# A change to a kernel

A Trainium2 kernel in raw Bass. Each change is traced through the code before it is run; then its result is given, and at the end why.

## The inputs

The reference program's inputs, by name, type and shape:

~~~text
x: float32 [16, 128, 128]
ctx_1024: float32 [16, 77, 128]
fside_BxSxS2_0: float32 [16, 128, 77]
mask_BxSxS2_ik1: int32 [16, 128, 77]
mask_BxS2_bf0: bool [16, 77]
mask_BxS2_bk0: bool [16, 77]
g_xattn: float32 [4]
g_ffn: float32 [4]
L0_xattn_wq_k: float32 [128, 128]
L0_xattn_wq_b: float32 [128]
L0_xattn_wk_k: float32 [128, 128]
L0_xattn_wk_b: float32 [128]
L0_xattn_wv_k: float32 [128, 128]
L0_xattn_wv_b: float32 [128]
L0_xattn_wo_k: float32 [128, 128]
L0_xattn_wo_b: float32 [128]
L0_ffn_gate_w: float32 [8, 128]
L0_ffn_w1: float32 [8, 128, 128]
L0_ffn_w2: float32 [8, 128, 128]
L1_xattn_Wq: float32 [128, 128]
L1_xattn_bq: float32 [128]
L1_xattn_Wk: float32 [128, 128]
L1_xattn_bk: float32 [128]
L1_xattn_Wv: float32 [128, 128]
L1_xattn_bv: float32 [128]
L1_xattn_Wo: float32 [128, 128]
L1_xattn_bo: float32 [128]
L1_ffn_router_w: float32 [8, 128]
L1_ffn_router_b: float32 [8]
L1_ffn_w1: float32 [8, 128, 512]
L1_ffn_b1: float32 [8, 512]
L1_ffn_w2: float32 [8, 512, 128]
L1_ffn_b2: float32 [8, 128]
L1_ffn_gamma: float32 [128]
L1_ffn_beta: float32 [128]
L2_xattn_Wq: float32 [128, 1024]
L2_xattn_bq: float32 [1024]
L2_xattn_Wk: float32 [128, 1024]
L2_xattn_bk: float32 [1024]
L2_xattn_Wv: float32 [128, 1024]
L2_xattn_bv: float32 [1024]
L2_xattn_Wo: float32 [1024, 128]
L2_xattn_bo: float32 [128]
L2_ffn_w1: float32 [512, 128]
L2_ffn_b1: float32 [512]
L2_ffn_w2: float32 [128, 512]
L2_ffn_b2: float32 [128]
L3_xattn_ln_g: float32 [128]
L3_xattn_ln_b: float32 [128]
L3_xattn_Wq: float32 [128, 512]
L3_xattn_Wkv: float32 [128, 1024]
L3_xattn_Wo: float32 [512, 128]
L3_ffn_Wr: float32 [128, 8]
L3_ffn_W1: float32 [8, 128, 512]
L3_ffn_b1: float32 [8, 512]
L3_ffn_W2: float32 [8, 512, 128]
L3_ffn_b2: float32 [8, 128]
~~~

## The kernel

This version passes the check below. Parts that the changes do not touch are left out, as marked.

~~~python
from contextlib import ExitStack
import concourse.bass as bass
from concourse import mybir
F32 = mybir.dt.float32
BF16 = mybir.dt.bfloat16
F16 = mybir.dt.float16
FP8 = mybir.dt.float8e4
U8 = mybir.dt.uint8
I32 = mybir.dt.int32
ALU = mybir.AluOpType
ACT = mybir.ActivationFunctionType
AXX = mybir.AxisListType.X
NB, S, D, K2 = 16, 128, 128, 77
EPS = 1e-5
NEG1 = -1.0e30
NEG3 = -3.3e38
CAP = 256
THR = 0.9
C_L0BQ, C_L0BK, C_L1BQ, C_L1BK, C_L1FB1, C_L2BQ, C_L2BK, C_L2FB1, C_L3FB1, C_LNG, C_LNB = (
    0, 1, 2, 3, 4, 8, 16, 24, 28, 60, 61)
NCOLS = 62
R_L2FB2, R_L0BV, R_L0BO, R_L1BV, R_L1BO, R_L1FB2, R_L2BV, R_L2BO, R_L3FB2 = (
    128 * i for i in (0, 1, 2, 3, 4, 5, 6, 14, 15))
NROWS = 128 * 23
KF_ID, KF_HM, KF_VM, KF_TRI, KF_IOTA, KF_MH, KF_J, KF_I, KF_E = 0, 128, 144, 152, 216, 224, 228, 243, 258
NKF = 266
KB_ID, KB_NEG, KB_ONE, KB_SEL, KB_M8, KB_T8, KB_LT, KB_EB = 0, 128, 512, 640, 1256, 1384, 1512, 1640
NKB = 1648
ROW = 258
FULL = 2048
NFIX, NDYN = 8, 15
NBLK = NFIX + NDYN
NWD = 5
NROW = 8 * FULL + 128 * NDYN
OUTSIDE = 1 << 20
NPAD = 11
WROW = 1028
INS = [
    ("kf", (128, NKF), F32), ("kb", (128, NKB), BF16), ("cols", (128, NCOLS), F32), ("rows", (92, 32), F32),
    ("gates", (128, 8), F32), ("gb", (128, 256), F32), ("mrow", (1, 2 * NB * K2), U8),
    ("x", (128, NB, D), F32), ("ctxT", (128, NB * K2), F32), ("fside", (128, NB, K2), F32),
    ("mask", (128, NB, K2), I32), ("w0", (128, 4, 128), F32), ("w1", (128, 4, 128), F32),
# ... lines 43 to 50 left out
HEADS = (16, 16, 16, 8)
BLOCKS = (1, 1, 8, 4)
HALVES = (2, 2, 2, 1)
SCALE = (1.0, 8 ** -0.5, 0.125, 0.125)
BIAS_V = (R_L0BV, R_L1BV, R_L2BV, None)
BIAS_O = (R_L0BO, R_L1BO, R_L2BO, None)
BIAS_Q = (None, C_L1BQ, C_L2BQ, None)
BIAS_K = (C_L0BK, C_L1BK, C_L2BK, None)
PREP_LEAD = 5
NP = 3
# ... lines 61 to 74 left out
        both = [("down0", g, 0), ("down0", g, 1)]
# ... lines 76 to 87 left out
def schedule():
    atts = [("A", l, b, h) for l in range(4) for b in range(NB) for h in range(HALVES[l])]
    place = {a[1:]: i for i, a in enumerate(atts)}
    beside = {0: [], 18: [("mrow",)], 21: [("vmask",)], 25: [("fprep",)]}
    for l in range(4):
        for p in range(8):
# ... lines 94 to 112 left out
    def ended(item, t):
        return item in start and start[item] + len(stages_of(item)) <= t
    def begun(item, lead, t):
        return item in start and start[item] + lead <= t
# ... lines 117 to 145 left out
    def add(item, t):
        start[item] = t
        for k, s in enumerate(stages_of(item)):
            rank = (0 if k == 1 else 1) if item[0] == "A" else 2
            for one in s if isinstance(s, list) else [s]:
                if one is not None:
                    plan.setdefault(t + k, []).append((rank, one if isinstance(one, tuple) else (one, *item)))
# ... lines 153 to 165 left out
def cuts(n, most):
    return [(a, min(most, n - a)) for a in range(0, n, most)]
# ... lines 168 to 185 left out
        self.at, self.nth, self.bank = {}, {}, {}
        counts, fills, outs, turn = {}, [0] * 4, [0] * 4, 0
        def take(key, n_outs):
            nonlocal turn
            i = turn % 4
            turn += 1
            before = outs[i]
            fills[i] += 1
            outs[i] += n_outs
            self.bank[key] = (i, fills[i], before, outs[i])
# ... lines 196 to 218 left out
            for k, s in enumerate(ring):
                self.slot[s] = (k % n, ring[k - n] if k >= n else None)
    def before(self, a, b):
        assert self.at[a] < self.at[b], (a, b)
        return a
def build(nc, I, out, disp):
    T = Tables()
    plan, nth = T.plan, T.nth
    ctx = ExitStack()
    with ctx:
        def sb(name, shape, dt=F32):
            return ctx.enter_context(nc.sbuf_tensor(name, shape, dt))
        def sem(name):
            return ctx.enter_context(nc.semaphore(name))
        kf = sb("kf_s", [128, NKF])
        kb = sb("kb_s", [128, NKB], BF16)
        cols = sb("cols_s", [128, NCOLS])
        l0bqs = sb("l0bqs", [128, 1])
        rows = sb("rows_s", [92, 32])
        rtmp = sb("rtmp", [92, 2, 32])
        r16 = sb("r16", [4, 32], F16)
        rsplit = sb("rsplit", [92, 3, 32], BF16)
        rows3 = sb("rows3", [3, NROWS], BF16)
        gates = sb("gates_s", [128, 8])
        gt = sb("gt", [128, 8])
        gb = sb("gb_s", [128, 2, 128])
        gbs = sb("gbs", [128, 2, 128])
        mrow = sb("mrow_s", [1, 2, NB * K2], BF16)
        X = sb("X", [128, NB, D])
        ctxT = sb("ctxT_s", [128, NB * K2 + 4])
        R1 = sb("R1", [128, 4096])
        fside = R1[:, 0:1232].rearrange("p (b k) -> p b k", b=NB)
        maski = R1[:, 1232:2464].bitcast(I32).rearrange("p (b k) -> p b k", b=NB)
        nm = R1[:, 2464:3080].bitcast(BF16).rearrange("p (b k) -> p b k", b=NB)
        W1E = R1[:, :].rearrange("p (e f) -> p e f", e=8)
        R2 = sb("R2", [128, 4096])
        f0w1 = R2[:, 0:1024].rearrange("p (e f) -> p e f", e=8)
        f0w2 = R2[:, 1024:2048].rearrange("p (e f) -> p e f", e=8)
        w0 = R2[:, 2048:2560].rearrange("p (a n) -> p a n", a=4)
        w1 = R2[:, 2560:3072].rearrange("p (a n) -> p a n", a=4)
        f1w1 = R2[:, 3072:3584]
        f1w2 = R2[:, 3584:4096].rearrange("p (a n) -> p a n", a=4)
        W2E = R2[:, :].rearrange("p (e n) -> p e n", e=8)
        w0h = sb("w0h", [64, 2, 128])
        w1h = sb("w1h", [64, 2, 128])
        R3 = sb("R3", [128, 4608])
        w2 = R3[:, 0:3072].rearrange("p (a n) -> p a n", a=3)
        w2o = R3[:, 3072:4096].rearrange("p (a n) -> p a n", a=8)
        f2w1 = R3[:, 4096:4608]
        ST = R3[:, 0:NB * ROW].rearrange("p (t n) -> p t n", t=NB)
        STid = R3[:, 0:NB * ROW].bitcast(I32).rearrange("p (t n) -> p t n", t=NB)
        f2w2 = sb("f2w2_s", [128, 4, 128])
        f2w2q = sb("f2w2q", [128, 4, 128], FP8)
        w3q = sb("w3q_s", [128, 512])
        w3kv = sb("w3kv_s", [128, 1024])
        w3o = sb("w3o_s", [128, 4, 128])
        gate0 = sb("gate0_s", [128, 8])
        wr3 = sb("wr3_s", [128, 8])
        qT = sb("qT", [128, 2, 8, 256])
        XB = qT[:, :, :, :].rearrange("p i a n -> p (i a n)")[:, 0:8 * ROW].rearrange("p (s n) -> p s n", s=8)
        XBid = qT[:, :, :, :].rearrange("p i a n -> p (i a n)")[:, 0:8 * ROW].bitcast(I32).rearrange(
            "p (s n) -> p s n", s=8)
        kT = sb("kT", [128, 2464])
        KD = [v.rearrange("p (j b a k) -> p j b a k", j=8, b=2, a=2) for v in (kT[:, :], R1[:, 0:2464])]
        KM = kT[:, :].rearrange("p (s h k) -> p s h k", s=2, h=16)
        V = sb("V", [128, 2, 2, 1024])
        WD = [V[:, :, :, :].rearrange("p s b n -> p (s b n)")[:, WROW * i:WROW * i + WROW] for i in range(3)]
        WD += [kT[:, WROW * i:WROW * i + WROW] for i in range(2)]
        VB = V[:, :, :, :].rearrange("p s b n -> p (s b n)")[:, 0:2880].rearrange(
            "p (s a c n) -> p s a c n", s=4, a=2, c=5)
        xn2 = sb("xn2", [128, 3, 2, 128])
        xn4 = sb("xn4", [128, 2, 4, 128])
        xT2 = sb("xT2", [128, 2, 256])
        xT4 = sb("xT4", [128, 2, 512])
        st = sb("st", [128, NB, 6])
        mv = sb("mv", [128, NB, 2])
        vv = sb("vv", [128, NB, 2])
        rs = sb("rs", [128, NB])
        P = sb("P", [128, NP, 640])
        mx = sb("mx", [128, 4, 8])
        kk = sb("kk", [128, 2, K2])
        sm = sb("sm", [128, 8, 8])
        rec = sb("rec", [128, 8, 8])
        PT = sb("PT", [128, 2, 8, 128])
        O = sb("O", [128, 3, 64])
        oT = sb("oT", [128, 4, 4, 128])
        hT = sb("hT", [128, 2, 4, 512])
        mrow8 = hT[0:1, 0, 0:2, :].rearrange("p a n -> p (a n)")[:, 0:616].bitcast(U8).rearrange(
            "p (a n) -> p a n", a=2)
        h8 = sb("h8", [128, 2, 4, 512], FP8)
        o16 = sb("o16", [128, 2, 4, 128], F16)
        hTf = hT[:, :, :, :].rearrange("p i a n -> p (i a n)")
        xTb = hTf[:, 0:256].rearrange("p (s n) -> p s n", s=2)
        hTb = hTf[:, 256:1280].rearrange("p (s k n) -> p s k n", s=2, k=4)
        OB = hTf[:, 1280:1792].rearrange("p (s n) -> p s n", s=4)
        B2E = hTf[:, 1792:2816].rearrange("p (e n) -> p e n", e=8)
        b2d = hTf[:, 2816:2816 + 128 * NWD].rearrange("p (s n) -> p s n", s=NWD)
        padrow = o16[:, :, :, :].rearrange("p i a n -> p (i a n)").bitcast(F32)[:, 0:ROW]
        padid = o16[:, :, :, :].rearrange("p i a n -> p (i a n)").bitcast(I32)[:, ROW - 1:ROW]
        lg = sb("lg", [128, NB, 8])
        pr = sb("pr", [128, NB, 8])
        rt = sb("rt", [128, 2, 4, 8])
        h8f = h8[:, :, :, :].rearrange("p i a n -> p (i a n)").bitcast(F32)
        bef = h8f[:, 0:256].rearrange("p (t i j) -> p t i j", t=4, i=8)
        beq = h8f[:, 256:512].rearrange("p (t i j) -> p t i j", t=4, i=8)
        RT = h8f[:, 512:640]
        cmpo = h8f[:, 640:1024].rearrange("p (a n) -> p a n", a=3)
        ksel = sb("ksel", [128, NB, 8])
        RR = sb("RR", [128, NB, 8])
        lo = sb("lo", [128, 1])
        thr = sb("thr", [128, 3])
        cb = sb("cb", [128, 3], BF16)
        md = sb("md", [128, 1])
        q0 = sb("q0", [128, 4])
        q0b = sb("q0b", [128, 2], BF16)
        wsel = sb("wsel", [128, NB, 8])
        t8 = sb("t8", [128, NB, 4])
        oh = sb("oh", [128, NB, 8], BF16)
        ohs = sb("ohs", [128, 4, 8], BF16)
        ohc = sb("ohc", [128, 8])
        ids = sb("ids_s", [128, NB], I32)
        slot = sb("slot", [128, NB], I32)
        nx = sb("nx", [128, 3, 8])
        AE = sb("AE", [128, NDYN, 9])
        DE = sb("DE", [128, NDYN, 8])
        be = sb("be", [128, 2, NDYN])
        bi = sb("bi", [128, 2, NDYN], I32)
        SP = ctx.enter_context(nc.psum_tensor("SP", [128, 4, 512], F32))
        BK = ctx.enter_context(nc.psum_tensor("BK", [128, 4, 512], F32))
        ident = kf[:, KF_ID:KF_ID + 128]
        LOADS = ("kf", "x0", "w0", "cols", "rows", "ctxT", "kb", "x1", "gates", "mask", "fside", "w0h", "w1h")
        REST = ("ids", "mrow", "gate0", "gb", "f0w1", "f0w2", "w1", "f1w1", "f1w2", "w2", "w2o", "f2w1", "f2w2", "w3q",
                "w3kv", "w3o", "wr3")
        d = {n: sem("d_" + n) for n in (*LOADS, *REST, "f3w1", "f3w2", "rows3", "pad", "b2e", "sent")}
        d_row = [sem(f"d_row{i}") for i in range(8)]
        d_expert = [sem(f"d_expert{i}") for i in range(NWD)]
        d_put = [sem(f"d_put{i}") for i in range(4)]
        dst = {"kf": kf[:], "kb": kb[:], "cols": cols[:], "rows": rows[:], "gates": gates[:],
               "gb": gb[:].rearrange("p a n -> p (a n)"), "x0": X[:, 0:2, :], "x1": X[:, 2:NB, :],
               "mrow": mrow8.rearrange("p a n -> p (a n)"), "ctxT": ctxT[:, 0:NB * K2], "fside": fside, "mask": maski,
               "w0": w0, "w1": w1, "w0h": w0h[:], "w1h": w1h[:], "gate0": gate0[:], "f0w1": f0w1, "f0w2": f0w2,
               "f1w1": f1w1, "f1w2": f1w2, "w2": w2[:], "w2o": w2o[:], "f2w1": f2w1[:], "f2w2": f2w2[:],
               "w3q": w3q[:], "w3kv": w3kv[:], "w3o": w3o[:], "wr3": wr3[:], "ids": ids[:]}
        src = {n: I[n] for n in (*LOADS, *REST) if n in I}
        src["x0"], src["x1"] = I["x"][:, 0:2, :], I["x"][:, 2:NB, :]
        src["w0h"], src["w1h"] = (I[n][:, 3, :].rearrange("(a p) n -> p a n", a=2) for n in ("w0", "w1"))
        s_full = [sem(f"s_bank_full{i}") for i in range(4)]
        s_out = [sem(f"s_bank_out{i}") for i in range(4)]
        s_score = sem("s_score")
        s_sp = [sem(f"s_scores_taken{i}") for i in range(2)]
        s_stats = sem("s_stats")
        s_rstd = sem("s_rstd")
        s_xn = sem("s_xn")
        s_max = sem("s_max")
        s_exp = sem("s_exp")
        s_sum = sem("s_sum")
        s_rec = sem("s_rec")
        s_pn = sem("s_p_scaled")
        s_km = sem("s_km")
        s_c8 = sem("s_ctx_rep")
        s_dve = sem("s_vector_own")
        s_pool = sem("s_pool_own")
        s_pads = sem("s_pads")
        s_rr = sem("s_router_values")
        s_end1 = sem("s_ffn1_added")
        s_end2 = sem("s_ffn2_added")
        s_bqs = sem("s_bqs")
        s_gt = sem("s_tanh")
        s_nm = sem("s_nm")
        s_mrow = sem("s_mrow")
        s_vm = sem("s_vmask")
        s_rsplit = sem("s_rsplit")
# ... lines 391 to 406 left out
        A_N = {(l, b, h): n for n, (l, b, h) in enumerate(
            (l, b, h) for l in range(4) for b in range(NB) for h in range(HALVES[l]))}
        A_OF = {n: ("A", *at) for at, n in A_N.items()}
        N_L0 = A_N[1, 0, 0]
        N_LATER = A_N[2, 0, 0]
        def full(stage, u=0):
            i, n, _, _ = T.bank[stage, u]
            return s_full[i], n
        def emptied(stage, u=0):
            i, _, _, n = T.bank[stage, u]
            return s_out[i], n
        def bank_of(stage, u=0):
            i, _, before, _ = T.bank[stage, u]
            return i, s_full[i], s_out[i], before
        def taken(n):
            return s_sp[n % 2], n // 2 + 1 + (n >= N_L0 and n % 2 == 0)
        def sums(l, b, h):
            n = A_N[l, b, h]
            return n + 1 - (32 if n >= N_LATER else 0)
        def exps(l, b, h):
            return A_N[l, b, h] + 1 - N_L0
        def scaled(l, b, h):
            return sums(l, b, h)
        def recs(l, b, h):
            return A_N[l, b, h] + 1
        def tiles_of(item):
            return [2 * item[2], 2 * item[2] + 1] if item[0] == "P" else list(range(4 * item[1], 4 * item[1] + 4))
        def xn_of(item, stage):
            if item[0] == "F3":
                return ST[:, 4 * item[1]:4 * item[1] + 4, 0:128]
            k = T.slot[stage][0]
            return xn2[:, k] if item[0] == "P" else xn4[:, k]
        def x_of(item, t):
            return ST[:, t, 128:256] if item[0] == "F3" else X[:, t, :]
        def put(k):
            return d_put[k % 4], 16 * (k // 4 + 1)
        def prep_n(item):
            return (8 * item[1] + item[2]) % 2
        def weights_of(l):
            return {0: (w0[:, 0, :], w0[:, 1, :], w0[:, 2, :]), 1: (w1[:, 0, :], w1[:, 1, :], w1[:, 2, :]),
                    2: (w2[:, 0, :], w2[:, 1, :], w2[:, 2, :]),
                    3: (w3q[:], w3kv[:, 0:512], w3kv[:, 512:1024])}[l]
        def keep_of(g):
            return qT[:, g % 2, 2 + 2 * (g // 2):4 + 2 * (g // 2), :].rearrange("p a n -> p (a n)")
        def xT_of(item):
            if item[0] == "P":
# ... lines 453 to 463 left out
            return xT4[:, n % 2, :], ((kind, f"F{last // 4 + 1}", last % 4), 3) if n > 1 else None
        def kd_of(l, sl):
            return (KD[sl], 0) if l == 2 else (KD[0], 4 * sl)
        def down_of(up):
            return ("down1", *up[1:]) if up[0] == "up1" else (up[0].replace("up", "down"), *up[1:])
        def tensor_program(e):
            seen = set()
            def once(*names):
                for n in names:
                    if n not in seen:
                        seen.add(n)
                        e.wait_ge(d[n], 16 * (3 if n == "rows3" else 1))
            def take(stage, u=0):
                i, f, o, before = bank_of(stage, u)
                if before:
                    e.wait_ge(o, before)
                return i, f
            def up0(g, h, k):
                i, f = take(("up0", g, h), k)
                once("f0w1")
                e.matmul(BK[:, i, :], f0w1[:, 4 * h + k, :], keep_of(g), start=True, stop=True).then_inc(f, 1)
            def mms(o, pairs):
                n = len(pairs)
                for i, (a, b) in enumerate(pairs):
                    m = e.matmul(o, a, b, start=(i == 0), stop=(i == n - 1), skip_group_check=True)
                return m
            for stage in plan:
                kind, *item = stage
                if kind == "lnT":
                    n = 2 if item[0] == "P" else 4
                    xn = xn_of(item, ("apply", *item))
                    i, f = take(stage)
                    once("kf")
                    e.wait_ge(s_xn, nth["apply", *item])
                    for j in range(n):
# ... lines 499 to 522 left out
                elif kind == "v":
# ... lines 524 to 526 left out
                    for b in (2 * p, 2 * p + 1):
                        for n0, n in cuts(64 * HEADS[l], 512):
                            i, f = take(stage, u)
                            pairs = [(ctxT[:, K2 * b:K2 * b + K2], Wv[:, n0:n0 + n])]
                            if BIAS_V[l] is not None:
                                once("kb", "rows3")
                                pairs.append((kb[0:3, KB_ONE:KB_ONE + K2], rows3[:, BIAS_V[l] + n0:BIAS_V[l] + n0 + n]))
                            mms(BK[0:K2, i, 0:n], pairs).then_inc(f, 1)
                            u += 1
# ... lines 536 to 541 left out
                elif kind == "kvv":
                    l, b = item[1:]
                    e.wait_ge(s_c8, 16 * l + b + 1)
                    for u, (c0, n) in enumerate(((0, 4), (4, 1))):
# ... lines 546 to 550 left out
                        once("kb", "rows3")
                        e.matmul(BK[:, i, 0:128 * n], kb[0:3, KB_ONE:KB_ONE + 128],
                                 rows3[:, BIAS_V[l]:BIAS_V[l] + 128].unsqueeze(1).broadcast_to([3, n, 128]),
                                 start=False, stop=True, skip_group_check=True).then_inc(f, 1)
                elif kind == "score":
                    l, b, h = item[1:]
                    n = A_N[l, b, h]
                    s, sl, bi = 2 * (n % 2), (8 * l + b // 2) % 2, b % 2
                    if n > 1:
                        e.wait_ge(*taken(n - 2))
                    qk = ("qk", "P", l, b // 2)
                    e.wait_ge(*emptied(qk, len(cuts(BLOCKS[l], 2)) - 1))
                    if l < 2:
                        e.wait_ge(s_km, 16 * l + b + 1)
                    else:
                        for u in range(len(cuts(BLOCKS[l], 2)), len(bank_uses(qk))):
                            e.wait_ge(*emptied(qk, u))
                    if n == 0:
                        once("kb")
                        e.wait_ge(s_nm, 1)
                    if n == N_L0:
                        e.wait_ge(s_mrow, 1)
                    for k2 in range(2):
                        o = SP[:, s + k2, 0:4 * K2].rearrange("p (h k) -> p h k", h=4)
                        if l == 0:
                            for q in range(3):
                                e.matmul(o, kb[:, KB_NEG + 128 * q:KB_NEG + 128 * q + 128],
                                         nm[:, b, :].unsqueeze(1).broadcast_to([128, 4, K2]), start=(q == 0),
                                         stop=False, skip_group_check=True)
                        elif l != 2:
                            e.matmul(o, kb[0:1, KB_ONE:KB_ONE + 128],
                                     mrow[:, l // 2, K2 * b:K2 * b + K2].unsqueeze(1).broadcast_to([1, 4, K2]),
                                     start=True, stop=False, skip_group_check=True)
                    for j in range(2 if l < 2 else 4):
                        if l < 2:
                            lhs = qT[:, sl, 0, 128 * bi:128 * bi + 128]
                            rhs = KM[:, b % 2, 8 * h + 4 * j:8 * h + 4 * j + 4, :]
                            o = SP[:, s + j, 0:4 * K2]
                        else:
                            kd, jb = kd_of(l, sl)
                            lhs = qT[:, sl, 4 * h + j, 128 * bi:128 * bi + 128]
                            rhs = kd[:, jb + 4 * h + j, bi].rearrange("p a k -> p (a k)")
                            o = SP[:, s + j // 2, 2 * K2 * (j % 2):2 * K2 * (j % 2) + 2 * K2]
                        m = e.matmul(o, lhs, rhs, start=(l == 2 and j % 2 == 0), stop=True, skip_group_check=True)
                    m.then_inc(s_score, 1)
                elif kind == "tr":
                    l, b, h = item[1:]
                    n = A_N[l, b, h]
                    p = P[:, n % NP, :]
                    if n == 0:
                        e.wait_ge(s_pads, 2)
                    if l == 1:
                        e.wait_ge(s_exp, exps(l, b, h))
                    else:
                        e.wait_ge(s_pn, scaled(l, b, h))
                    for u in range(2):
                        i, f = take(stage, u)
                        if l < 2:
                            for j in range((4, 1)[u]):
                                m = e.transpose(BK[:, i, 128 * j:128 * j + 128],
                                                p[:, 128 * (4 * u + j):128 * (4 * u + j) + 128], ident)
                        else:
                            for j in range(4):
                                m = e.transpose(BK[0:K2, i, 128 * j:128 * j + 128],
                                                p[:, K2 * (4 * u + j):K2 * (4 * u + j) + K2], ident)
                        m.then_inc(f, 1)
                elif kind == "pv":
# ... lines 618 to 631 left out
                    else:
                        sl, bi = (8 * l + b // 2) % 2, b % 2
                        for u in range(len(bank_uses(("v", "P", l, b // 2)))):
                            e.wait_ge(*emptied(("v", "P", l, b // 2), u))
                        for a in range(2):
                            i, f = take(stage, a)
                            for j in range(4):
                                m = e.matmul(BK[:, i, 128 * j:128 * j + 128],
                                             V[:, sl, bi, 128 * (4 * h + j):128 * (4 * h + j) + 128],
                                             PT[:, n % 2, 2 * j + a, :], start=True, stop=True, skip_group_check=True)
                            m.then_inc(f, 1)
# ... lines 643 to 647 left out
                elif kind == "wo":
# ... lines 649 to 664 left out
                    if BIAS_O[l] is not None:
                        once("kb", "rows3")
                        pairs.append((kb[0:3, KB_ONE:KB_ONE + 128], rows3[:, BIAS_O[l]:BIAS_O[l] + 128]))
                    mms(BK[:, i, 0:128], pairs).then_inc(f, 1)
                elif kind in ("route0", "route3a"):
# ... lines 670 to 701 left out
                elif kind == "down0":
# ... lines 703 to 705 left out
                    for k in range(4):
                        i, f = take(stage, k)
                        e.wait_ge(*emptied(("up0", g, h), k))
                        for j in range(4):
                            m = e.matmul(BK[:, i, 128 * j:128 * j + 128], hT[:, hs, k, 128 * j:128 * j + 128],
                                         f0w2[:, 4 * h + k, :], start=True, stop=True, skip_group_check=True)
                        m.then_inc(f, 1)
# ... lines 713 to 720 left out
                elif kind in ("down1", "down2"):
                    i, f = take(stage)
                    up = (kind.replace("down", "up"), *item)
                    if kind == "down1":
                        hs, w, row = hT[:, T.slot[up][0]], f1w2, R_L1FB2
                        once("f1w2", "rows3")
                    else:
# ... lines 728 to 731 left out
                    for j in range(4):
                        m = mms(BK[:, i, 128 * j:128 * j + 128],
                                [(hs[:, k, 128 * j:128 * j + 128], w[:, k, :]) for k in range(4)]
                                + [(kb[0:3, KB_ONE:KB_ONE + 128], rows3[:, row:row + 128])])
                    m.then_inc(f, 1)
                elif kind == "slots":
# ... lines 738 to 740 left out
                    e.wait_ge(s_onehot, g + 1)
                    e.matmul(o, kb[0:1, KB_ONE:KB_ONE + 128],
                             kb[0:1, KB_EB:KB_EB + 8].unsqueeze(1).broadcast_to([1, 4, 8]), start=True, stop=False,
                             skip_group_check=True)
                    if g:
                        e.matmul(o, kb[:, KB_ONE:KB_ONE + 128], ohs[:, g - 1:g, :].broadcast_to([128, 4, 8]), start=False,
                                 stop=False, skip_group_check=True)
                    for j in range(3):
                        e.matmul(BK[:, i, 8 * j + 8:32], kb[:, KB_ONE:KB_ONE + 128],
                                 oh[:, 4 * g + j:4 * g + j + 1, :].broadcast_to([128, 3 - j, 8]), start=False, stop=False,
                                 skip_group_check=True)
                    e.matmul(o, kb[:, KB_LT:KB_LT + 128], oh[:, 4 * g:4 * g + 4, :].rearrange("p t e -> p (t e)"),
                             start=False, stop=True, skip_group_check=True).then_inc(f, 1)
                elif kind == "blocks":
                    i, f = take(stage)
                    e.matmul(BK[:, i, 0:8], kb[:, KB_ONE:KB_ONE + 128], ohs[:, 3, :], start=True, stop=True).then_inc(f, 1)
                elif kind == "bT":
                    k = item[0]
# ... lines 759 to 782 left out
        def scalar_program(e):
            seen = set()
            def once(s, n):
                if s.name not in seen:
                    seen.add(s.name)
                    e.wait_ge(s, n)
            for stage in plan:
# ... lines 790 to 806 left out
                elif kind == "qk":
                    l, p = item[1:]
                    sl = prep_n(item)
                    cq, ck = BIAS_Q[l], BIAS_K[l]
                    u = 0
# ... lines 812 to 816 left out
                    for j0, nj in cuts(BLOCKS[l], 2):
                        i, _, o, _ = bank_of(stage, u)
                        e.wait_ge(*full(stage, u))
                        for j in range(nj):
                            s_, q_ = BK[:, i, 256 * j:256 * j + 256], qT[:, sl, j0 + j, :]
                            if l == 0:
                                once(s_bqs, 1)
# ... lines 824 to 832 left out
                    for j0, nj in cuts(BLOCKS[l], 3) if l > 1 else ():
                        i, _, o, _ = bank_of(stage, u)
                        kd, jb = kd_of(l, sl)
                        e.wait_ge(*full(stage, u))
                        for j in range(nj if ck is not None else 1):
# ... lines 838 to 846 left out
                elif kind == "v":
                    l, p = item[1:]
                    sl = prep_n(item)
                    u = 0
                    if l == 2 and p < 2:
# ... lines 852 to 855 left out
                    for b in range(2):
                        for n0, n in cuts(64 * HEADS[l], 512):
                            i, _, o, _ = bank_of(stage, u)
                            e.wait_ge(*full(stage, u))
                            e.copy(V[0:K2, sl, b, n0:n0 + n], BK[0:K2, i, 0:n]).then_inc(o, 1)
                            u += 1
                elif kind == "kvk":
# ... lines 863 to 936 left out
                elif kind in ("up0", "search", "up1"):
                    for up in [("up0", 0, 0), ("up0", 0, 1)] if kind == "search" else [stage]:
# ... lines 939 to 945 left out
                        for k in range(4):
# ... lines 947 to 951 left out
                            else:
                                e.activation(hT[:, hs, k, :], BK[:, i, :], ACT.Gelu).then_inc(o, 1)
                elif kind == "up2":
                    g = item[1]
# ... lines 956 to 983 left out
        def vector_program(e):
# ... lines 985 to 987 left out
            def once(s, n):
                if s.name not in seen:
                    seen.add(s.name)
                    e.wait_ge(s, n)
            def mine(i):
                own[0] += 1
                return i.then_inc(s_dve, 1)
            def settled():
                e.wait_ge(s_dve, own[0])
            def x_settled():
                if x_last:
                    e.wait_ge(*x_last[-1])
            for stage in plan:
# ... lines 1001 to 1114 left out
                elif kind == "pv":
                    l, b, h = item[1:]
                    n = A_N[l, b, h]
                    if l < 2:
# ... lines 1119 to 1125 left out
                        e.tensor_tensor(O[:, n % 3, :].rearrange("p (h d) -> p h d", d=8),
                                        BK[:, i, 0:64].rearrange("p (h d) -> p h d", d=8),
                                        rec[:, n % 8, :].unsqueeze(2).broadcast_to([128, 8, 8]), ALU.mult).then_inc(o, 1)
                    else:
                        i, _, o, _ = bank_of(stage, 1)
# ... lines 1131 to 1175 left out
                elif kind == "rankb":
                    bf_ = bef[:].rearrange("p t i j -> p t (i j)")
                    bq_ = beq[:].rearrange("p t i j -> p t (i j)")
                    tri = kf[:, KF_TRI:KF_TRI + 64].unsqueeze(1).broadcast_to([128, 4, 64])
                    settled()
                    mine(e.tensor_tensor(bq_, bq_, tri, ALU.mult))
# ... lines 1182 to 1185 left out
                elif kind == "ksum":
                    g = item[1]
                    a, b = 4 * g, 4 * g + 4
                    pj = pr[:, a:b, :].unsqueeze(2).broadcast_to([128, 4, 8, 8])
                    settled()
                    for i in range(4):
# ... lines 1192 to 1209 left out
                elif kind == "search":
# ... lines 1211 to 1214 left out
                    mine(e.memset(lo[:], -8.0))
                    j3 = kf[:, KF_IOTA + 5:KF_IOTA + 8]
                    step = 4.0
                    for it in range(14):
# ... lines 1219 to 1283 left out
                elif kind == "route3b":
# ... lines 1285 to 1287 left out
                    def bc(ap):
                        return ap.broadcast_to([128, 4, 8])
# ... lines 1290 to 1295 left out
                    settled()
                    mine(e.tensor_tensor(ws, ws, kf[:, KF_IOTA:KF_IOTA + 8].unsqueeze(1).broadcast_to([128, 4, 8]), ALU.mult))
                    settled()
                    mine(e.tensor_reduce(t8[:, a:b, 1], ws, AXX, ALU.max))
# ... lines 1300 to 1326 left out
                elif kind == "blocks":
                    i, _, o, _ = bank_of(stage)
                    kj = kf[:, KF_J:KF_J + NDYN]
                    ki = kf[:, KF_I:KF_I + NDYN]
                    more = DE[:].rearrange("p i e -> p (i e)").rearrange("p (e j) -> p e j", e=8)
                    ends = AE[:, :, 1:9]
                    mine(e.memset(AE[:, :, 0], 1.0))
                    e.wait_ge(*full(stage))
                    e.tensor_tensor(more, BK[:, i, 0:8].unsqueeze(2).broadcast_to([128, 8, NDYN]),
                                    kj.unsqueeze(1).broadcast_to([128, 8, NDYN]), ALU.is_gt).then_inc(o, 1)
                    e.wait_ge(*emptied(stage))
                    mine(e.tensor_reduce(nx[:, 0, :], more, AXX, ALU.add))
# ... lines 1339 to 1341 left out
                    mine(e.tensor_tensor(ends, nx[:, 1:2, :].broadcast_to([128, NDYN, 8]),
                                         ki.unsqueeze(2).broadcast_to([128, NDYN, 8]), ALU.is_le))
                    mine(e.tensor_tensor(nx[:, 2, :], nx[:, 0, :], nx[:, 1, :], ALU.subtract))
                    settled()
                    mine(e.tensor_tensor(DE[:], AE[:, :, 0:8], ends, ALU.subtract))
                    mine(e.scalar_tensor_tensor(nx[:, 2, :], nx[:, 2, :], 128.0, kf[:, KF_E:KF_E + 8], ALU.mult, ALU.add))
                    settled()
                    mine(e.tensor_tensor(DE[:], DE[:], nx[:, 2:3, :].broadcast_to([128, NDYN, 8]), ALU.mult))
# ... lines 1350 to 1353 left out
                    mine(e.scalar_tensor_tensor(be[:, 0, :], AE[:, :, 8], float(8 * FULL), be[:, 0, :], ALU.mult, ALU.add))
                    mine(e.tensor_scalar(bi[:, 1, :], be[:, 1, :], 7.0, None, ALU.min))
                    settled()
                    e.scalar_tensor_tensor(bi[:, 0, :], ki, 128.0, be[:, 0, :], ALU.mult, ALU.add).then_inc(s_list, 1)
                elif kind == "bT":
                    k = item[0]
# ... lines 1360 to 1377 left out
        def pool_program(e):
            own = [0]
            def mine(i):
                own[0] += 1
                return i.then_inc(s_pool, 1)
            def settled():
                e.wait_ge(s_pool, own[0])
# ... lines 1385 to 1389 left out
            e.tensor_scalar(l0bqs[:], cols[:, C_L0BQ:C_L0BQ + 1], 8 ** -0.5, None, ALU.mult).then_inc(s_bqs, 1)
            e.wait_ge(d["kf"], 16)
            for stage in plan:
                kind, *item = stage
                if kind in ("stats", "zstats"):
                    tiles = tiles_of(item)
                    a, b = tiles[0], tiles[-1] + 1
                    half = kf[:, KF_MH:KF_MH + b - a]
                    e.wait_ge(s_stats, nth[stage])
                    mine(e.tensor_scalar(vv[:, a:b, 0], mv[:, a:b, 1], EPS, None, ALU.add))
# ... lines 1400 to 1414 left out
                elif kind == "rows":
# ... lines 1416 to 1425 left out
                    settled()
                    mine(e.tensor_tensor(rtmp[:, 1, :], rtmp[:, 0, :], rsplit[:, 1, :], ALU.subtract))
                    settled()
                    e.tensor_copy(rsplit[:, 2, :], rtmp[:, 1, :]).then_inc(s_rsplit, 1)
                    e.wait_ge(d["mask"], 16)
                    e.tensor_scalar(nm, maski, -1.0, 1.0, ALU.mult, ALU.add).then_inc(s_nm, 1)
                elif kind == "mrow":
                    e.wait_ge(d["mrow"], 16)
                    e.tensor_scalar(mrow[:, 0, :], mrow8[:, 0, :], NEG1, None, ALU.mult)
                    e.tensor_scalar(mrow[:, 1, :], mrow8[:, 1, :], -NEG3, NEG3, ALU.mult, ALU.add).then_inc(s_mrow, 1)
                elif kind == "vmask":
                    for i in range(4):
                        m = e.tensor_copy(VB[:, i, :, :, 64:72],
                                          kf[:, KF_VM:KF_VM + 8].unsqueeze(1).unsqueeze(1).broadcast_to([128, 2, 5, 8]))
                    m.then_inc(s_vm, 1)
                elif kind == "fprep":
                    e.wait_ge(s_gt, 1)
                    e.wait_ge(d["gb"], 16)
                    e.tensor_scalar(gbs[:], gb[:], gt[:, 5:6], None, ALU.mult).then_inc(s_gbs, 1)
                    e.wait_ge(d["f2w2"], 16)
                    e.tensor_copy(f2w2q[:], f2w2[:], saturate=False).then_inc(s_f2q, 1)
                elif kind == "kvk":
                    l, b = item[1:]
                    n = 16 * l + b
                    e.wait_ge(*emptied(stage))
                    if n > 1:
                        e.wait_ge(s_score, A_N[(n - 2) // 16, (n - 2) % 16, 1] + 1)
                    e.tensor_tensor(KM[:, b % 2, :, :], kk[:, b % 2, :].unsqueeze(1).broadcast_to([128, 16, K2]),
                                    kf[:, KF_HM:KF_HM + 16].unsqueeze(2).broadcast_to([128, 16, K2]),
                                    ALU.mult).then_inc(s_km, 1)
                elif kind == "sum" and item[1] != 1:
                    l, b, h = item[1:]
                    n = A_N[l, b, h]
                    if l == 0:
                        if n == 0:
                            e.wait_ge(d["fside"], 16)
                        pv = P[:, n % NP, 0:616].rearrange("p (k h) -> p k h", h=8)
                        e.wait_ge(s_sum, sums(l, b, h))
                        e.tensor_tensor(pv, pv, fside[:, b, :].unsqueeze(2).broadcast_to([128, K2, 8]),
                                        ALU.mult).then_inc(s_pn, 1)
                    else:
                        pv = P[:, n % NP, 0:616].rearrange("p (h k) -> p h k", h=8)
                        e.wait_ge(s_rec, recs(l, b, h))
                        e.tensor_tensor(pv, pv, rec[:, n % 8, :].unsqueeze(2).broadcast_to([128, 8, K2]),
                                        ALU.mult).then_inc(s_pn, 1)
                elif kind == "end1":
                    g = item[1]
                    z = xn_of(item, ("apply", *item))
                    if g == 0:
                        e.wait_ge(s_gbs, 1)
                    e.wait_ge(s_xn, nth["zapply", *item])
                    mine(e.tensor_tensor(z, z, gbs[:, 0:1, :].broadcast_to([128, 4, 128]), ALU.mult))
                    settled()
                    e.tensor_tensor(z, z, gbs[:, 1:2, :].broadcast_to([128, 4, 128]), ALU.add).then_inc(s_z, 1)
                elif kind == "ids":
                    e.wait_ge(d["ids"], 16)
# ... lines 1482 to 1498 left out
        def sync_program(e):
            for n in LOADS:
                e.dma_start(dst[n], src[n]).then_inc(d[n], 16)
            for stage in plan:
                kind, *item = stage
                if kind == "rows":
                    for n in REST:
                        e.dma_start(dst[n], src[n]).then_inc(d[n], 16)
                    e.wait_ge(s_rsplit, 1)
                    for k in range(3):
# ... lines 1509 to 1512 left out
                    for k in range(NPAD):
                        e.dma_start(disp[128 * n * k:128 * n * (k + 1), :].rearrange("(p a) n -> p a n", a=n),
                                    padrow.unsqueeze(1).broadcast_to([128, n, ROW])).then_inc(d["pad"], 16)
                elif kind == "load3a":
                    e.wait_ge(*emptied(("wo", "A", 2, 15, 1)))
# ... lines 1518 to 1521 left out
                elif kind == "ids":
                    e.wait_ge(*emptied(("up2", "F2", 3), 3))
                    e.dma_start(B2E, I["b2e"].unsqueeze(0).broadcast_to([128, 8, 128])).then_inc(d["b2e"], 16)
                elif kind == "blocks":
                    def weights(k):
                        i, s = k - NFIX, (k - NFIX) % NWD
                        ex = e.value_load(bi[0:1, 1, i:i + 1], min_val=0, max_val=7)
                        if i >= NWD:
                            e.wait_ge(*emptied(("bdown", k - NWD)))
                        e.dma_start(WD[s], I["f3p"][bass.DynSlice(ex, 1), :, :].rearrange("e p f -> p (e f)")).then_inc(
                            d_expert[s], 16)
                        e.dma_start(b2d[:, s, :], I["b2e"][bass.DynSlice(ex, 1), :].broadcast_to([128, 128])).then_inc(
                            d_expert[s], 16)
# ... lines 1535 to 1541 left out
                        weights(k)
                    for k in range(NFIX, NBLK):
                        row = e.value_load(bi[0:1, 0, k - NFIX:k - NFIX + 1], min_val=0, max_val=NROW - 128)
                        e.wait_ge(*put(k - 8))
                        e.dma_start(XB[:, k % 8, :], disp[bass.DynSlice(row, 128), :]).then_inc(d_row[k % 8], 16)
                        if k - 1 >= NFIX + NWD:
                            weights(k - 1)
                    weights(NBLK - 1)
            for k in range(NBLK - 4, NBLK):
                e.wait_ge(*put(k))
        block = ctx.enter_context(nc.Block())
        block.sync(sync_program)
        block.gpsimd(pool_program)
        block.scalar(scalar_program)
        block.vector(vector_program)
        block.tensor(tensor_program)
def kernel(**a):
    import numpy as np
    import ml_dtypes
    import concourse.bacc as bacc
    from concourse.bass_utils import run_bass_kernel_spmd
    f = {k: np.asarray(v) for k, v in a.items()}
    cc = np.ascontiguousarray
    bf = ml_dtypes.bfloat16
    p = np.arange(128)
    kf = np.zeros((128, NKF), np.float32)
    kf[:, KF_ID:KF_ID + 128] = np.eye(128)
    kf[:, KF_HM:KF_HM + 16] = p[:, None] // 8 == np.arange(16)[None]
    kf[:, KF_VM:KF_VM + 8] = p[:, None] % 8 == np.arange(8)[None]
    kf[:, KF_TRI:KF_TRI + 64] = (np.arange(8)[None, :] < np.arange(8)[:, None]).reshape(-1)
    kf[:, KF_IOTA:KF_IOTA + 8] = 8 - np.arange(8)
    kf[:, KF_MH:KF_MH + 4] = -0.5
    kf[:, KF_J:KF_J + NDYN] = 128 * np.arange(1, NDYN + 1)
    kf[:, KF_I:KF_I + NDYN] = np.arange(NDYN)
    kf[:, KF_E:KF_E + 8] = FULL * np.arange(8) + 128
    kb = np.zeros((128, NKB), np.float32)
    kb[:, KB_ID:KB_ID + 128] = np.eye(128)
    r = np.float32(-1e9)
    for i in range(3):
        h = np.float32(bf(r))
        kb[:, KB_NEG + 128 * i:KB_NEG + 128 * i + 128] = np.eye(128) * h
        r = np.float32(r - h)
    kb[:, KB_ONE:KB_ONE + 128] = 1
    for i in range(24):
        kb[i, KB_SEL + K2 * (i % 8):KB_SEL + K2 * (i % 8) + K2] = 1
    kb[:, KB_M8:KB_M8 + 128] = p[:, None] % 8 == p[None, :] % 8
    kb[:, KB_LT:KB_LT + 128] = p[:, None] < p[None, :]
    kb[:, KB_EB:KB_EB + 8] = FULL * np.arange(8)
    kb[:, KB_T8:KB_T8 + 128] = (p[:, None] % 8 == p[None, :] % 8) & (p[:, None] // 8 < p[None, :] // 8)
    col = lambda v: v.reshape(-1, 128).T
    m = {
        "kf": kf, "kb": kb.astype(bf),
        "cols": np.concatenate([col(f[n]) for n in ("L0_xattn_wq_b", "L0_xattn_wk_b", "L1_xattn_bq", "L1_xattn_bk")]
                               + [col(f["L1_ffn_b1"][0]), col(f["L2_xattn_bq"]), col(f["L2_xattn_bk"]),
                                  col(f["L2_ffn_b1"]), col(f["L3_ffn_b1"].reshape(-1)), col(f["L3_xattn_ln_g"]),
                                  col(f["L3_xattn_ln_b"])], 1),
        "rows": np.concatenate([f["L2_ffn_b2"], f["L0_xattn_wv_b"], f["L0_xattn_wo_b"], f["L1_xattn_bv"],
                                f["L1_xattn_bo"], f["L1_ffn_b2"][0], f["L2_xattn_bv"], f["L2_xattn_bo"],
                                f["L3_ffn_b2"].reshape(-1)]).reshape(92, 32),
        "gates": np.broadcast_to(np.concatenate([f["g_xattn"], f["g_ffn"]])[None], (128, 8)),
        "gb": np.broadcast_to(np.concatenate([f["L1_ffn_gamma"], f["L1_ffn_beta"]])[None], (128, 256)),
        "mrow": np.stack([f["mask_BxS2_bf0"], f["mask_BxS2_bk0"]]).reshape(1, -1),
        "x": f["x"].transpose(1, 0, 2),
        "ctxT": f["ctx_1024"].transpose(2, 0, 1).reshape(128, -1),
        "fside": f["fside_BxSxS2_0"].transpose(1, 0, 2),
        "mask": f["mask_BxSxS2_ik1"].transpose(1, 0, 2),
        "w0": np.stack([f["L0_xattn_" + n] for n in ("wq_k", "wk_k", "wv_k", "wo_k")], 1),
        "w1": np.stack([f["L1_xattn_" + n] for n in ("Wq", "Wk", "Wv", "Wo")], 1),
        "gate0": f["L0_ffn_gate_w"].T,
        "f0w1": f["L0_ffn_w1"].transpose(2, 0, 1),
        "f0w2": f["L0_ffn_w2"].transpose(2, 0, 1),
        "f1w1": f["L1_ffn_w1"][0], "f1w2": f["L1_ffn_w2"][0].reshape(4, 128, 128).transpose(1, 0, 2),
        "w2": np.stack([f["L2_xattn_" + n] for n in ("Wq", "Wk", "Wv")], 1),
        "w2o": f["L2_xattn_Wo"].reshape(8, 128, 128).transpose(1, 0, 2),
        "f2w1": f["L2_ffn_w1"].T, "f2w2": f["L2_ffn_w2"].T.reshape(4, 128, 128).transpose(1, 0, 2),
        "w3q": f["L3_xattn_Wq"], "w3kv": f["L3_xattn_Wkv"],
        "w3o": f["L3_xattn_Wo"].reshape(4, 128, 128).transpose(1, 0, 2),
        "b2e": f["L3_ffn_b2"], "wr3": f["L3_ffn_Wr"],
        "f3p": np.concatenate([f["L3_ffn_W1"], f["L3_ffn_W2"].reshape(8, 4, 128, 128).transpose(0, 2, 1, 3).reshape(
            8, 128, 512), f["L3_ffn_b1"].reshape(8, 4, 128).transpose(0, 2, 1)], 2),
        "ids": (128 * np.arange(NB)[None] + p[:, None]).astype(np.int32),
    }
    nc = bacc.Bacc("TRN2", target_bir_lowering=False, num_devices=1)
    aps, arrays = {}, {}
    for name, shape, dt in INS:
# ... lines 1627 to 1629 left out
        aps[name] = nc.dram_tensor("in_" + name, list(shape), dt, kind="ExternalInput").ap()
    out = nc.dram_tensor("out_x", [NB, 128, 128], F32, kind="ExternalOutput").ap()
    disp = nc.dram_tensor("disp", [NROW, ROW], F32).ap()
# ... lines 1633 to 1636 left out
~~~

## The check

Each version is built for the chip and then run in the instruction-level simulator with its race detector on. The run must end, and the outputs must be finite and agree with the reference within bounds. A version can fail by a data race, a semaphore race, a deadlock, NaN or inf, wrong values, a read of memory that it has not written, or a refusal by the build. The simulator fills memory that was never written with NaN and refuses most reads of bytes that still belong to an earlier tile. The race detector takes semaphore waits and drains, with what follows from them, as order. Queue order serves between TensorE's matmuls and transposes, except in the row-tile case below; on another engine it does not order a compute instruction's write after an earlier compute instruction's read, whatever the distance. It also counts as data races, when nothing orders them, two engines on one PSUM bank and 32-partition quadrant, reads included; two matmuls from different row tiles of one tiling mode into one bank and quadrant; and two Pool instructions in which different Q7 cores both read or both write the same 16 partitions, the cores being counted from each operand's start partition. A wait on an engine's compute instruction covers its earlier compute instructions. Most reads of SBUF or PSUM bytes last written under another tensor's name are refused, padding included.

## Change 1, to the kernel above

~~~diff
--- before.py
+++ after.py
@@ -280,7 +280,7 @@
             "p (s n) -> p s n", s=8)
         kT = sb("kT", [128, 2464])
         KD = [v.rearrange("p (j b a k) -> p j b a k", j=8, b=2, a=2) for v in (kT[:, :], R1[:, 0:2464])]
-        KM = kT[:, :].rearrange("p (s h k) -> p s h k", s=2, h=16)
+        KM = kT[:, 0:2 * 4 * K2].rearrange("p (s h k) -> p s h k", s=2, h=4)
         V = sb("V", [128, 2, 2, 1024])
         WD = [V[:, :, :, :].rearrange("p s b n -> p (s b n)")[:, WROW * i:WROW * i + WROW] for i in range(3)]
         WD += [kT[:, WROW * i:WROW * i + WROW] for i in range(2)]
@@ -583,8 +583,9 @@
                                      start=True, stop=False, skip_group_check=True)
                     for j in range(2 if l < 2 else 4):
                         if l < 2:
-                            lhs = qT[:, sl, 0, 128 * bi:128 * bi + 128]
-                            rhs = KM[:, b % 2, 8 * h + 4 * j:8 * h + 4 * j + 4, :]
+                            r0 = 64 * h + 32 * j
+                            lhs = qT[r0:r0 + 32, sl, 0, 128 * bi:128 * bi + 128]
+                            rhs = KM[r0:r0 + 32, b % 2, :, :]
                             o = SP[:, s + j, 0:4 * K2]
                         else:
                             kd, jb = kd_of(l, sl)
@@ -1450,8 +1451,8 @@
                     e.wait_ge(*emptied(stage))
                     if n > 1:
                         e.wait_ge(s_score, A_N[(n - 2) // 16, (n - 2) % 16, 1] + 1)
-                    e.tensor_tensor(KM[:, b % 2, :, :], kk[:, b % 2, :].unsqueeze(1).broadcast_to([128, 16, K2]),
-                                    kf[:, KF_HM:KF_HM + 16].unsqueeze(2).broadcast_to([128, 16, K2]),
+                    e.tensor_tensor(KM[:, b % 2, :, :], kk[:, b % 2, :].unsqueeze(1).broadcast_to([128, 4, K2]),
+                                    kf[:, KF_HM:KF_HM + 4].unsqueeze(2).broadcast_to([128, 4, K2]),
                                     ALU.mult).then_inc(s_km, 1)
                 elif kind == "sum" and item[1] != 1:
                     l, b, h = item[1:]
@@ -1566,7 +1567,7 @@
     p = np.arange(128)
     kf = np.zeros((128, NKF), np.float32)
     kf[:, KF_ID:KF_ID + 128] = np.eye(128)
-    kf[:, KF_HM:KF_HM + 16] = p[:, None] // 8 == np.arange(16)[None]
+    kf[:, KF_HM:KF_HM + 4] = p[:, None] % 32 // 8 == np.arange(4)[None]
     kf[:, KF_VM:KF_VM + 8] = p[:, None] % 8 == np.arange(8)[None]
     kf[:, KF_TRI:KF_TRI + 64] = (np.arange(8)[None, :] < np.arange(8)[:, None]).reshape(-1)
     kf[:, KF_IOTA:KF_IOTA + 8] = 8 - np.arange(8)
~~~

### Trace

1. The diff, hunk by hunk.
   - Hunk 1: `KM` becomes `kT[:, 0:2 * 4 * K2]`, columns 0 to 615 of `kT`, shaped [128, 2, 4, 77]. It was [128, 2, 16, 77].
   - Hunk 2: for l < 2 the score matmuls take `lhs` and `rhs` from 32 partitions at `r0 = 64 * h + 32 * j`. The output stays `SP[:, s + j, 0:4 * K2]`. No semaphore changes.
   - Hunk 3: the Pool `kvk` multiply writes 4 head planes instead of 16, using `KF_HM:KF_HM + 4`.
   - Hunk 4: the host constant in those 4 columns becomes `p % 32 // 8 == 0..3`; columns 4 to 15 stay zero.

2. Hunk 1, sizes. 2 * 4 * 77 = 616 elements, and `kT` has 2464 columns, so the slice is in bounds and splits exactly. The name behind the bytes is still `kT`. `b % 2` gives planes at columns 0 to 307 and 308 to 615. No space is added.

3. Hunks 3 and 4, values. Does each score contraction still pick the right head? Partition p holds channel p, and its head is p // 8. Slot hh keeps `kk` on partitions where p % 32 // 8 == hh.
   - h=0, j=0: rows 0 to 31, slots 0 to 3 are heads 0 to 3.
   - h=0, j=1: rows 32 to 63, heads 4 to 7.
   - h=1, j=1: rows 96 to 127, heads 12 to 15.
   The old slice `KM[:, b % 2, 8 * h + 4 * j:8 * h + 4 * j + 4, :]` named the same heads 8h+4j onward. The rows left out of the contraction were multiplied by zero before, so the sums agree.

4. Hunk 3, legality. Output, `kk` and mask broadcast are all [128, 4, 77], in SBUF, fp32, starting at partition 0. Among the printed lines, `KF_HM` is read only by this instruction. All 616 columns read by the scores are written by this Pool multiply, after `e.wait_ge(*emptied(stage))`, and the score waits with `e.wait_ge(s_km, 16 * l + b + 1)`.

5. Reuse of a `KM` plane. Can `kvk` for b overwrite a plane that a score still reads? With n = 2 the wait is `s_score >= A_N[0, 0, 1] + 1` = 2, which is both halves of b=0. `s_score` is attached to the j=1 matmul, while j=0 sits in another row tile. The Trainium skill's TensorE page says that matmuls of concurrent row tiles complete in program order, so a single increment on the last one is sound. At n = 17 (l=1, b=1) the wait names `A_N[0, 15, 1] + 1` = 32. The reuse is covered.

6. Operand positions. `r0` takes 0, 32 (h=0) and 64, 96 (h=1), with both operands on the same partitions. Those are the starts that the TensorE page names for 32-row tiles. The output starts at PSUM partition 0 and has 128 rows and 308 fp32 columns, which is 1232 bytes of one 2048-byte bank. Nothing here is illegal.

7. The two score matmuls of one stage are now in different row tiles. Do they meet in one bank? j=0 writes bank s and j=1 writes bank s+1, so against each other they are disjoint. Against the next stage, n+1 uses the other value of `2 * (n % 2)`; n+2 returns to the same banks only after `e.wait_ge(*taken(n - 2))`, a release by the reader of the scores.

8. Mask matmuls against score matmuls, l = 0. Into bank s+k2 go three matmuls with `kb[:, KB_NEG + 128 * q:...]`, whose contraction is 128 rows, the full array. Then a 32-row matmul accumulates into the same bank. The counted conflict is between different row tiles of one tiling mode. A 128-row matmul is not a 32-row tile, so this pair is outside that rule as the check words it. The score has `start=False`, and the group began with `start=(q == 0)`, so it adds onto the mask.

9. Mask matmuls against score matmuls, l = 1. The branch `elif l != 2` issues
   `e.matmul(o, kb[0:1, KB_ONE:KB_ONE + 128], mrow[:, l // 2, ...], start=True, stop=False, ...)`.
   Its contraction is one partition, partition 0, so it needs only the 32-row tile at row 0. Trips by hand for n = 32 (l=1, b=0, h=0), where s = 0:
   - k2=0: row tile 0 into bank 0, quadrants 0 to 3.
   - k2=1: row tile 0 into bank 1, quadrants 0 to 3.
   - j=0: r0 = 0, row tile 0 into bank 0. Same tile, so queue order holds.
   - j=1: r0 = 32, row tile 32 into bank 1.
   Bank 1 thus receives one write from row tile 0 and one from row tile 32, both 32 rows high by 128 columns wide. Is anything between them? The waits of the stage (`taken(n - 2)`, `emptied(qk, ...)`, `s_km`, `s_mrow`) all stand before the k2 loop. Between the k2=1 mask and the j=1 score there is only the j=0 matmul, with no wait and no increment.

10. Does queue order cover that pair? The PSUM page of the Trainium skill states that different row tiles cannot access one PSUM bank at the same time and that software must synchronise them; otherwise it is a collision or silently wrong sums. The check likewise excepts row tiles from TensorE queue order. The old code contracted 128 rows here, so the score was never a different 32-row tile. The pair is unordered.

11. Extent. For n = 33 (h=1), s = 2: mask tile 0 into banks 2 and 3, then r0 = 64 into bank 2 and r0 = 96 into bank 3, so both pairs conflict. A middle trip, b=8, h=0, repeats n = 32 with s = 0. The last, b=15, h=1, n = 63, s = 2, repeats n = 33. Every layer-1 score stage has the conflict, at 308 columns per matmul.

12. Layers 2 and 3 take the `else` branch with full `qT[:, ...]` operands, so their scores keep 128 rows; layer 3's one-row mask precedes a full-array matmul. Neither is altered.

13. Weighing. Values, sizes, reuse of `KM` and operand positions close. Layer 0 closes on the full-height mask. Layer 1 leaves a one-row mask matmul in row tile 0 and a score matmul in row tile 32, 64 or 96 writing one bank and all its quadrants with nothing between them. That comes from the fixed order within one stage, so it holds on every schedule. A refusal of the 32-row operands by the builder is only a remote alternative. The forecast is a PSUM data race reported in layer 1.

Verdict before the run: it fails with a data race (chance of passing: 6 in 100).

### Result

The version failed with a data race.

~~~text
PsumBankConflict: PSUM bank conflict (core 0): PE WRITE(SP) and the earlier PE WRITE(SP) both use PSUM bank 1, partitions 0-31, and nothing orders them: the earlier instruction is PE instruction #1026 and engine PE is only synchronized with PE instructions through #1020. PSUM collision: two Tensor Engine matmuls from different row tiles (stationary operands at SBUF partitions 0 and 32, tiling mode 32x128) write the same PSUM bank quadrant (partitions 0-127 and 0-127) without ordering. The PE array runs different row tiles of one tiling mode concurrently; on trn2 this is NRT error 1004 (PSUM_COLLISION) at 4 or more fp32 columns per matmul and silently wrong sums at 1-2 columns.
Prior Instruction I-9028 :  PE Matmult out=[dt.float32@SP_set+512:[[2048, 128], [1, 308]]] in=[dt.bfloat16@mrow_s_set:[[2464, 1], [0, 4], [1, 77]], dt.bfloat16@kb_s_set+512:[[1648, 1], [1, 128]]] start_tensor_calc=True stop_tensor_calc=False tile_size=(32, 128) tile_position=(0, 0) 
Current Instruction I-9030 :  PE Matmult out=[dt.float32@SP_set+512:[[2048, 128], [1, 308]]] in=[dt.float32@kT_set+78848:[[2464, 32], [1, 308]], dt.float32@qT_set+131072:[[4096, 32], [1, 128]]] start_tensor_calc=False stop_tensor_calc=True tile_size=(32, 128) tile_position=(32, 0)  update:S[s_score]++1
~~~

## Trying a fix

Step 9 found this: I-9028 is the k2=1 mask of `n` = 32 in tile (0, 0), I-9030 the j=1 score in tile (32, 0), both on bank 1. Layer 1 needs a completion wait between its masks and scores; this keeps the 32-row scores and four-plane `KM`.

~~~diff
--- before.py
+++ after.py
@@ -366,4 +366,5 @@
         s_out = [sem(f"s_bank_out{i}") for i in range(4)]
         s_score = sem("s_score")
+        s_mask1 = sem("s_mask1")
         s_sp = [sem(f"s_scores_taken{i}") for i in range(2)]
         s_stats = sem("s_stats")
@@ -579,7 +580,10 @@
                                          stop=False, skip_group_check=True)
                         elif l != 2:
-                            e.matmul(o, kb[0:1, KB_ONE:KB_ONE + 128],
-                                     mrow[:, l // 2, K2 * b:K2 * b + K2].unsqueeze(1).broadcast_to([1, 4, K2]),
-                                     start=True, stop=False, skip_group_check=True)
+                            m = e.matmul(o, kb[0:1, KB_ONE:KB_ONE + 128],
+                                         mrow[:, l // 2, K2 * b:K2 * b + K2].unsqueeze(1).broadcast_to([1, 4, K2]),
+                                         start=True, stop=False, skip_group_check=True)
+                    if l == 1:
+                        m.then_inc(s_mask1, 1)
+                        e.wait_ge(s_mask1, n - N_L0 + 1)
                     for j in range(2 if l < 2 else 4):
                         if l < 2:
~~~

The k2=1 mask increments `s_mask1`, and the wait covers the k2=0 mask too, so every layer-1 score follows both masks. The count runs from 1 to 32, and TensorE waits only on its own earlier matmul, so no deadlock arises. One semaphore is added. The remaining risk is a left-out line that relied on `kT` columns 616 to 2463 having been written by the old `KM`. That risk looks small. Chance of passing: 85 in 100.

The patched version passed the check.

The run confirms that the wait on `s_mask1` orders the pair; the patched version was not run on a chip. It cures the fault with a real completion wait. It orders more than needed at h=0, where the j=0 score shares its mask's row tile. The forecast's risk about `kT`, a guess at left-out lines, did not show.

## Why change 1 failed

The rule is in the message and in the Trainium skill's PSUM page: two matmuls from different row tiles of one tiling mode need synchronisation before they write one bank and quadrant, and queue order does not supply it. Before the change the layer-1 score contracted all 128 partitions, so the mask's row tile 0 met no other 32-row tile there. Whether the two overlap on a chip, with the j=0 score issued between them, was not run.

The trace in hindsight. Step 9 decided it, with step 10 giving the rule. The numbers of steps 2, 6 and 11 recount: 616 columns, 1232 bytes, n = 33 and n = 63 at s = 2.

The result settles the doubt over the builder in step 13: the 32-row operands built. The full-height mask beside a 32-row score in layer 0, step 8, drew no report before the failure and stands in the patched version; a simulator pass does not settle the chip there. The failing run stopped before the conflicts of step 11 at h=1, so it did not show them.

To carry over. When a matmul's contraction is cut to a smaller row tile, check every other matmul into the same PSUM bank and quadrant, one-row bias or mask matmuls included: if one of the same tiling mode sits in another row tile, the queue does not order the pair, and while they stay so placed a wait that covers the earlier one's completion, or an explicit drain, must.
